# A change to a kernel

A Trainium2 kernel in raw Bass. Each change is traced through the code before it is run; then its result is given, and at the end why.

## The inputs

From the reference program:

~~~python
kernel_name = 'mk_conv_attn_hybrid_d2_conv_nchw256_r4_ddac19'
~~~

The reference program's inputs, by name, type and shape:

~~~text
x: float32 [4, 64, 56, 56]
L0_conv_w1c: float32 [32, 64]
L0_conv_b1c: float32 [32]
L0_conv_w2c: float32 [32, 64]
L0_conv_b2c: float32 [32]
L0_conv_w3c: float32 [64, 64]
L0_conv_b3c: float32 [64]
L0_conv_bn1_g: float32 [32]
L0_conv_bn1_b: float32 [32]
L0_conv_bn1_m: float32 [32]
L0_conv_bn1_v: float32 [32]
L0_conv_cw1: float32 [32, 32]
L0_conv_bn2_g: float32 [32]
L0_conv_bn2_b: float32 [32]
L0_conv_bn2_m: float32 [32]
L0_conv_bn2_v: float32 [32]
L0_conv_cw2: float32 [8, 32]
L0_conv_cw2_b: float32 [8]
L1_attn_att_w: float32 [192]
L1_attn_z_w: float32 [64, 128]
L1_attn_z_b: float32 [64]
L1_attn_r_w: float32 [64, 128]
L1_attn_r_b: float32 [64]
L1_attn_f_w: float32 [64, 128]
L1_attn_f_b: float32 [64]
L1_ffn_Wg: float32 [64, 8]
L1_ffn_bg: float32 [8]
L1_ffn_W1: float32 [8, 64, 256]
L1_ffn_b1: float32 [8, 256]
L1_ffn_W2: float32 [8, 256, 64]
L1_ffn_b2: float32 [8, 64]
~~~

## The kernel

This version passes the check below. Parts that the changes do not touch are left out, as marked.

~~~python
from contextlib import ExitStack
import numpy as np
import concourse.bass as bass
from concourse import mybir
F32 = mybir.dt.float32
F16 = mybir.dt.float16
ALU = mybir.AluOpType
ACT = mybir.ActivationFunctionType
AX = mybir.AxisListType
B, C, H, W = 4, 64, 56, 56
PIX = H * W
PAIRS = B // 2
K, PAD = 7, 3
# ... lines 14 to 17 left out
ROWS = 8
CH = ROWS * W
NCH = H // ROWS
STEPS = 2 * K
# ... lines 22 to 25 left out
BANK = 512
EPS = 1e-5
# ... lines 28 to 30 left out
    at, out = 0, {}
# ... lines 32 to 35 left out
CONV_COLS, CONV_N = columns([
# ... lines 37 to 42 left out
def conv_prepare(nc, x, consts, tok_c, cst, tok, x1, x2p, x3st, x3_dram, x3_sent):
    with ExitStack() as ctx:
        def sb(name, shape, dt=F32):
            return ctx.enter_context(nc.sbuf_tensor(name, shape, dt))
        def sem(name):
            return ctx.enter_context(nc.semaphore(name))
# ... lines 49 to 54 left out
        var = sb("cp_var", [128, PAIRS])
        rstd = sb("cp_rstd", [128, PAIRS])
# ... lines 57 to 60 left out
        psx = ctx.enter_context(nc.psum_tensor("cp_psx", [128, 2, 4, BANK], F32))
# ... lines 62 to 80 left out
        def mat(name, i=0, n=128):
            a = CONV_COLS[name][0] + i * n
            return cst[:, a:a + n]
        with nc.Block() as block:
# ... lines 85 to 106 left out
                def link(ins):
                    n[0] += 1
                    ins.then_inc(dve, 1)
                    v.wait_ge(dve, n[0])
                v.wait_ge(c_in, 16)
                v.tensor_copy(half[:, 0:1], vec("mhalf"))
                v.tensor_copy(half[:, 1:2], vec("mhalf"))
# ... lines 114 to 161 left out
            def _(act):
# ... lines 163 to 165 left out
                for k in range(NCH):
                    act.wait_ge(conv_done, k + 1)
                    ps = psx[:, k % 2, :, 0:CH]
                    rows = slice(PAD + k * ROWS, PAD + (k + 1) * ROWS)
# ... lines 170 to 200 left out
def conv_main(nc, x, cst, front, win, x3_dram, x3_sent, conv_out, tres_in, last_in):
    with ExitStack() as ctx:
        def sb(name, shape, dt=F32):
            return ctx.enter_context(nc.sbuf_tensor(name, shape, dt))
        def psum(name, shape):
            return ctx.enter_context(nc.psum_tensor(name, shape, F32))
        def sem(name):
            return ctx.enter_context(nc.semaphore(name))
# ... lines 209 to 212 left out
        hid = sb("cm_hid", [128, 2, B, CH])
# ... lines 214 to 250 left out
        LAST = STEPS - 1
# ... lines 252 to 254 left out
        def mat(name, n=128):
            a = CONV_COLS[name][0]
            return cst[:, a:a + n]
# ... lines 258 to 267 left out
        tres, xa = tokens_of_front(front), second_window(win)
        with nc.Block() as block:
# ... lines 270 to 382 left out
            def _(act):
# ... lines 384 to 394 left out
                def logits(s):
                    act.wait_ge(logit_done, s + 1)
                    act.activation(lg[:, s % RING, :], ps_lg[:, 0:CH], ACT.Identity,
                                   bias=lane_bias(s)).then_inc(logit_out, 1)
# ... lines 399 to 425 left out
                def widened(c):
# ... lines 427 to 429 left out
                    act.copy(rden[:, :], ps_lg[:, 0:CH]).then_inc(wide_out, 1)
# ... lines 431 to 450 left out
            def _(pe):
                def hidden(s):
# ... lines 453 to 456 left out
                    for q in range(n):
                        for b in range(B):
                            rows = slice(32 * b, 32 * b + 32)
# ... lines 460 to 463 left out
                def logits(s):
# ... lines 465 to 476 left out
                def rotate(c, turn):
                    pe.wait_ge(run_done, min(N, (c + 1) * STEPS + turn))
# ... lines 479 to 516 left out
TT = 128
NT = -(-PIX // TT)
LAST = PIX - (NT - 1) * TT
GROUP = 4
NG = -(-NT // GROUP)
E, HID = 8, 256
HT = E * HID // 128
EP = E // 2
# ... lines 525 to 531 stand in the diff
TVEC = {n: i for i, n in enumerate(["keep", "one", "wa", "wb", "wc", "bz", "br", "bf"])}
def tokens_of_front(front):
    return front[:, 0:PAIRS * PIX].rearrange("p (t n) -> p t n", t=PAIRS)
def second_window(win):
    return win[:, 1, :, :].rearrange("p s n -> p (s n)")[:, 0:PAIRS * PIX].rearrange("p (t n) -> p t n", t=PAIRS)
def columns_of(k):
    return slice(k * CH, (k + 1) * CH) if isinstance(k, int) else bass.ds(k * CH, CH)
def tile_tokens(n):
    return TT if n < NT - 1 else LAST
def group_tiles(g):
    return range(GROUP * g, min(NT, GROUP * (g + 1)))
def attention(nc, tok, tres, xa, xhat, xT, xs, vh, vl, wa, attn, tres_in, last_in, t1_dram, in_t, rden_dram):
    with ExitStack() as ctx:
        def sb(name, shape, dt=F32):
            return ctx.enter_context(nc.sbuf_tensor(name, shape, dt))
        def psum(name, shape):
            return ctx.enter_context(nc.psum_tensor(name, shape, F32))
        def sem(name):
            return ctx.enter_context(nc.semaphore(name))
# ... lines 551 to 555 left out
        DP, DN = 16, CH // 16
# ... lines 557 to 566 left out
        den = sb("at_den", [DP, DN])
        mean = sb("at_mean", [128, PAIRS, 2 * NT])
        var = sb("at_var", [128, PAIRS, 2 * NT])
        rstd = sb("at_rstd", [128, PAIRS, 2 * NT])
        mhalf = sb("at_mhalf", [128, 2 * NT])
        flat = attn[:, :, :].rearrange("p b n -> p (b n)")
        sq = [flat[:, t * NT * 128:(t + 1) * NT * 128].rearrange("p (n c) -> p n c", c=128) for t in range(PAIRS)]
# ... lines 574 to 584 left out
        turned_out = sem("at_turned_out")
        centred = sem("at_centred")
        squared = sem("at_squared")
        var_done = sem("at_var_done")
        mhalf_set = sem("at_mhalf_set")
        rstd_done = sem("at_rstd_done")
        normed = sem("at_normed")
        back = sem("at_back")
        back_out = sem("at_back_out")
# ... lines 594 to 597 left out
        spread = [sem(f"at_spread{t}") for t in range(PAIRS)]
# ... lines 599 to 618 left out
        def mat(name, i=0, n=128):
            a = TOK_COLS[name][0] + i * n
            return tok[:, a:a + n]
# ... lines 622 to 624 left out
        def tiles(s):
# ... lines 626 to 640 left out
        def back_bank(t, g):
            return ps_a if (t * NG + g) % 2 else ps_m[:, RB - 1, :]
        def first_bank(k):
            return ps_s[:, k % 4 // 2, k % 2, 0:CH]
        with nc.Block() as block:
# ... lines 646 to 695 left out
            def _(pe):
                def turn(t, g):
                    if t * NG + g >= 2:
                        pe.wait_ge(turned_out, t * NG + g - 1)
                    for n in group_tiles(g):
                        w = tile_tokens(n)
                        ins = pe.transpose(ps_m[0:w, (t * NG + g) % 2, (n % GROUP) * 128:(n % GROUP) * 128 + 128],
                                           tres[:, t, n * TT:n * TT + w], mat("ident"))
                    ins.then_inc(turned, 1)
                def turn_back(t, g):
                    if t * NG + g >= 2:
                        pe.wait_ge(back_out, t * NG + g - 1)
                    for n in group_tiles(g):
                        w = tile_tokens(n)
                        ins = pe.transpose(back_bank(t, g)[:, (n % GROUP) * TT:(n % GROUP) * TT + w],
                                           xT[0:w, t, n, :], mat("ident")[0:w, 0:w])
                    ins.then_inc(back, 1)
# ... lines 713 to 813 left out
            def _(act):
# ... lines 815 to 840 left out
                def turn_out(t, g):
                    tiles = group_tiles(g)
                    w = tile_tokens(tiles[-1])
                    act.wait_ge(turned, t * NG + g + 1)
                    act.copy(xT[0:w, t, tiles[0]:tiles[-1] + 1, :].rearrange("p n c -> p (n c)"),
                             ps_m[0:w, (t * NG + g) % 2, 0:128 * len(tiles)]).then_inc(turned_out, 1)
                def square(t):
                    act.wait_ge(centred, t + 1)
                    act.activation(sq[t], xT[:, t, :, :], ACT.Square).then_inc(squared, 1)
                def turn_back_out(t, g):
                    tiles = group_tiles(g)
                    n = sum(tile_tokens(a) for a in tiles)
                    act.wait_ge(back, t * NG + g + 1)
                    act.copy(xhat[:, t, tiles[0] * TT:tiles[0] * TT + n],
                             back_bank(t, g)[:, 0:n]).then_inc(back_out, 1)
                def first_half(t):
                    act.wait_ge(back_out, (t + 1) * NG)
                    act.activation(hi[t], xhat[:, t, :], ACT.Identity, bias=vec("one"),
                                   scale=vec("keep")).then_inc(hi_done, 1)
# ... lines 860 to 875 left out
            def _(v):
                n = [0]
                def link(ins):
                    n[0] += 1
                    ins.then_inc(chain, 1)
                    v.wait_ge(chain, n[0])
# ... lines 882 to 886 left out
                def rows(t):
                    return xT[:, t, :, :].rearrange("p n (i c) -> p (n i) c", i=2)
                def add(t):
# ... lines 890 to 894 left out
                def means(t):
                    v.wait_ge(turned_out, NG * (t + 1))
                    link(v.tensor_reduce(mean[:, t, :], rows(t), AX.X, ALU.add))
                    link(v.tensor_scalar(mean[:, t, :], mean[:, t, :], 1.0 / C, None, ALU.mult))
                def centre(t):
                    v.tensor_tensor(rows(t), rows(t), mean[:, t, :].unsqueeze(2).broadcast_to([128, 2 * NT, C]),
                                    ALU.subtract).then_inc(centred, 1)
                def variance(t):
                    v.wait_ge(squared, t + 1)
                    link(v.tensor_reduce(var[:, t, :], sq[t].rearrange("p n (i c) -> p (n i) c", i=2), AX.X, ALU.add))
                    v.tensor_scalar(var[:, t, :], var[:, t, :], 1.0 / C, EPS, ALU.mult, ALU.add).then_inc(var_done, 1)
                def normalize(t):
                    v.wait_ge(rstd_done, t + 1)
                    v.tensor_tensor(rows(t), rows(t), rstd[:, t, :].unsqueeze(2).broadcast_to([128, 2 * NT, C]),
                                    ALU.mult).then_inc(normed, 1)
                def second_half(t):
                    v.wait_ge(hi_done, t + 1)
                    v.scalar_tensor_tensor(out=lo[t], in0=xhat[:, t, :], scalar=vec("keep"), in1=hi[t],
                                           op0=ALU.mult, op1=ALU.subtract).then_inc(split, 1)
# ... lines 914 to 926 left out
                        ins = v.tensor_scalar(proj[part, i, 64 * d:64 * d + 64], mat("drop")[part, 0:64],
                                              vec("wc")[part], None, ALU.mult)
# ... lines 929 to 931 left out
                    v.tensor_copy(proj[part, i, 63:64], vec("wa")[part])
# ... lines 933 to 953 left out
                def invert(n):
                    v.wait_ge(gathered, (n + 1) * 32)
                    v.tensor_tensor(den[:, :], halves[:, 0, :], halves[:, 1, :], ALU.add).then_inc(den_summed, 1)
                    v.wait_ge(den_summed, n + 1)
                    v.reciprocal(den[:, :], den[:, :]).then_inc(inverted, 1)
                def multiply(m, k, n):
                    v.wait_ge(rden_in, (n + 1) * 16)
                    v.tensor_tensor(attn[:, m, columns_of(k)], attn[:, m, columns_of(k)], rden[:, :],
                                    ALU.mult).then_inc(divided, 1)
                def body(b, q, i, par):
                    step = (b, q) if isinstance(q, int) else None
                    for e in range(RO):
                        if b < B:
                            v.wait_ge(rough_done, i * RO + e + 1)
                            v.tensor_reduce(mpart[:, e // NCH, e % NCH:e % NCH + 1], ps_m[0:NORM, e % RB, 0:CH],
                                            AX.X, ALU.max).then_inc(rough_max, 1)
# ... lines 970 to 975 left out
                    if b < B:
                        v.wait_ge(rough_max, i * RO + RO)
                        v.tensor_reduce(mtop[:, :], mpart[:, :, :], AX.X, ALU.max).then_inc(top_done, 1)
# ... lines 979 to 991 left out
def gates_and_experts(nc, tok, ffn_c, wa, xhat, xT, attn, tres, in_t, t1_dram, out):
    with ExitStack() as ctx:
        def sb(name, shape, dt=F32):
            return ctx.enter_context(nc.sbuf_tensor(name, shape, dt))
        def sem(name):
            return ctx.enter_context(nc.semaphore(name))
        R = NT * 2
        NHB = 8
# ... lines 1000 to 1011 stand in the diff
        lg = sb("ge_lg", [128, R, E])
        eq = sb("ge_eq", [128, R, E])
        one1 = sb("ge_one1", [128, R, E])
        best = sb("ge_best", [128, 4, R])
        hid = sb("ge_hid", [128, NHB, CH])
        wide = sb("ge_wide", [128, CH])
        part = sb("ge_part", [128, EP, CH])
        total = sb("ge_total", [128, 2, CH])
        spread16 = sb("ge_spread16", [128, 2 * EP * 128], F16)
        ps = ctx.enter_context(nc.psum_tensor("ge_ps", [128, 8, BANK], F32))
        g3 = hid[:, 0:6, :].rearrange("p (g j) n -> p g j n", j=3)
        own = [attn[:, 2 * t:2 * t + 2, :].rearrange("p b n -> p (b n)") for t in range(PAIRS)]
        sq = [own[t][:, 0:NT * 128].rearrange("p (n c) -> p n c", c=128) for t in range(PAIRS)]
        own16 = [own[t].bitcast(F16).rearrange("p (b n) -> p b n", b=4) for t in range(PAIRS)]
# ... lines 1026 to 1035 stand in the diff
        used = sem("ge_used")
        dve = sem("ge_dve")
        wt_zero = sem("ge_wt_zero")
        cast = sem("ge_cast")
# ... lines 1040 to 1047 stand in the diff
        back = sem("ge_back")
        back_out = sem("ge_back_out")
        hi_done = sem("ge_hi_done")
        split = sem("ge_split")
# ... lines 1052 to 1058 left out
        w_out = sem("ge_w_out")
# ... lines 1060 to 1069 left out
        def mat(name, i=0, n=128):
            cols, tile = (FFN_COLS, ffn) if name in FFN_COLS else (TOK_COLS, tok)
            a = cols[name][0] + i * n
            return tile[:, a:a + n]
# ... lines 1074 to 1081 stand in the diff
        def order(ep):
            return [((2 * ep + a) * 2 + h, a, h) for h in range(2) for a in range(2)]
        def units(eng, body):
            for k in range(NCH):
# ... lines 1086 to 1092 left out
        with nc.Block() as block:
            @block.sync
            def _(sp):
                sp.dma_start(ffn[:, :], ffn_c).then_inc(ffn_in, 16)
                sp.dma_start(tres[:, 1, :], t1_dram[1]).then_inc(in_t[1], 16)
# ... lines 1098 to 1103 left out
                def body(b, k, u, before):
                    sp.wait_ge(res_done, u + 1)
                    i = b % 2
                    sp.dma_start(bass.AP(tensor=out.tensor, offset=b * C * PIX + k * CH, ap=[[PIX, C], [1, CH]]),
                                 tres[64 * i:64 * i + 64, b // 2, columns_of(k)]).then_inc(sent, 16)
# ... lines 1109 to 1111 left out
            def _(pe):
                def gate(t, k, j):
                    n = (t * NCH + k) * 3 + j
                    at = columns_of(k)
# ... lines 1116 to 1120 left out
                    for i in range(2):
                        ins = pe.matmul(ps[64 * i:64 * i + 64, n % 4, 0:CH], wa[:, j * C:(j + 1) * C],
                                        attn[:, 2 * t + i, at], start=False, stop=True, tile_position=(0, 64 * i))
                    ins.then_inc(gate_done, 1)
                def turn(t, g):
                    at, n = tokens_of(g)
                    pe.wait_ge(used, t * NCH + min(NCH, -(-(at + n) // CH)))
                    if g >= 2:
                        pe.wait_ge(turned_out, t * NG + g - 1)
                    elif t > 0:
# ... lines 1131 to 1146 stand in the diff
                    pe.wait_ge(back_out, (t + 1) * NG)
                    for n in range(NT):
                        w = tile_tokens(n)
                        ins = pe.matmul(ps_n[0:w, 1, 16 * n:16 * n + 16], xhat[:, t, n * TT:n * TT + w],
                                        mat("wg", 0, 2 * E), start=True, stop=True)
                    ins.then_inc(logits_done, 1)
                def turn_weights(t, g):
                    pe.wait_ge(w_done, t + 1)
                    if g >= 2:
                        pe.wait_ge(w_out, t * NG + g - 1)
                    for n in group_tiles(g):
                        w = tile_tokens(n)
                        ins = pe.transpose(ps_n[0:16, g % 2, n % GROUP * TT:n % GROUP * TT + w],
# ... lines 1160 to 1188 stand in the diff
                def outer(j, u, before):
                    ep = j // HP2
                    n, a, h = order(ep)[j % HP2]
                    if j % HP2 == 0 and (before or ep >= 2):
                        pe.wait_ge(part_done, u * EP + ep - 1)
                    pe.wait_ge(gelu_done, u * HT + j + 1)
                    ins = pe.matmul(ps_o[64 * a:64 * a + 64, ep % 2, 0:CH], mat("w2", n, C), hid[:, j % NHB, :],
# ... lines 1196 to 1198 left out
                def weights(b, k, u, ep):
                    if ep >= 1 or not (isinstance(u, int) and u == 0):
                        pe.wait_ge(wide_out, u * EP + ep)
                    s = (b % 2) * EP + ep
                    pe.matmul(ps_w[:, 0:CH], spread16[:, s * 128:(s + 1) * 128], wt[:, b // 2, columns_of(k)],
                              start=True, stop=True).then_inc(wide_done, 1)
# ... lines 1205 to 1224 stand in the diff
                            hidden(j)
                        if first % HP2 == 0 and first > 0:
                            weights(b, k, u, first // HP2 - 1)
                        elif first == 0 and before:
                            weights(*before, u - 1, EP - 1)
                        for j in group:
                            if j >= HP2:
                                outer(j - HP2, u, before)
                            elif before:
# ... lines 1234 to 1240 stand in the diff
                    i = b % 2
                    pe.wait_ge(sum_done, u * 3 + 3)
                    pe.matmul(ps_t[64 * i:64 * i + 64, 0:CH], mat("fold", 0, C), total[:, 1, :], start=True,
                              stop=True, tile_position=(0, 64 * i)).then_inc(total_done, 1)
                pe.wait_ge(cast, 2)
                pe.wait_ge(w1l_done, 1)
                pe.wait_ge(tanh_done, 3 * NB)
# ... lines 1248 to 1253 left out
            def _(act):
                def tanh(t, k, j):
                    g = t * NCH + k
                    act.wait_ge(gate_done, 3 * g + j + 1)
                    if j == 0 and g >= 2:
                        act.wait_ge(used, g - 1)
                    act.activation(g3[:, g % 2, j, :], ps[:, (3 * g + j) % 4, 0:CH], ACT.Tanh,
                                   bias=vec("bz") if j == 0 else hb[:, j - 1:j],
# ... lines 1262 to 1278 stand in the diff
                def weight_exp(t):
                    act.wait_ge(diff_done, t + 1)
                    act.activation(best[:, 2, :], best[:, 1, :], ACT.Exp).then_inc(exp_done, 1)
                def weights_half(t, g):
# ... lines 1283 to 1322 stand in the diff
                def body(b, k, u, before):
                    for j in range(HT):
                        n = order(j // HP2)[j % HP2][0]
# ... lines 1326 to 1334 stand in the diff
            @block.vector
            def _(v):
                n_dve = [0]
                def link(ins):
                    n_dve[0] += 1
                    ins.then_inc(dve, 1)
                    v.wait_ge(dve, n_dve[0])
                def residual_of_gates(t, k):
                    g = t * NCH + k
                    at = columns_of(k)
                    z, r, f = (g3[:, g % 2, j, :] for j in range(3))
                    v.wait_ge(in_t[t], 16)
                    v.wait_ge(tanh_done, 3 * (g + 1))
                    v.scalar_tensor_tensor(out=r, in0=r, scalar=1.0, in1=xhat[:, t, at], op0=ALU.add, op1=ALU.mult)
                    link(v.scalar_tensor_tensor(out=f, in0=f, scalar=1.0, in1=z, op0=ALU.add, op1=ALU.mult))
# ... lines 1350 to 1369 stand in the diff
                    v.tensor_tensor(lo[t], xhat[:, t, :], hi[t], ALU.subtract).then_inc(split, 1)
                def biased(t):
                    v.wait_ge(logits_done, t + 1)
                    for a, w in ((0, NT - 1), (NT - 1, NT)):
                        p = TT if a == 0 else LAST
                        bg = mat("bg", 0, 2 * E)[0:p].unsqueeze(1).broadcast_to([p, w - a, 2 * E])
                        ins = v.tensor_tensor(lg[0:p, 2 * a:2 * w, :].rearrange("p (n i) e -> p n (i e)", i=2),
                                              ps_n[0:p, 1, 16 * a:16 * w].rearrange("p (n c) -> p n c", c=16),
                                              bg, ALU.add)
                    link(ins)
# ... lines 1380 to 1388 left out
                def first_expert():
                    largest(0, one1[:, :, :])
                    link(v.scalar_tensor_tensor(out=lg[:, :, :], in0=one1[:, :, :], scalar=-3.0e38, in1=lg[:, :, :],
                                                op0=ALU.mult, op1=ALU.add))
                def second_expert():
                    largest(1, eq[:, :, :])
                    v.tensor_tensor(best[:, 1, :], best[:, 1, :], best[:, 0, :], ALU.subtract).then_inc(diff_done, 1)
                def weights(t):
# ... lines 1397 to 1401 left out
                    link(v.tensor_tensor(eq[:, :, :], eq[:, :, :], wide_best(1), ALU.mult))
                    v.tensor_tensor(lg[:, :, :], one1[:, :, :], eq[:, :, :], ALU.add).then_inc(w_done, 1)
                def weights_out(t, g):
                    at, n = tokens_of(g)
                    v.wait_ge(w_half, t * NG + g + 1)
                    v.tensor_tensor(wt[32:48, t, at:at + n], ps_n[0:16, g % 2, 0:n], wt[0:16, t, at:at + n],
                                    ALU.subtract).then_inc(w_out, 1)
# ... lines 1409 to 1460 stand in the diff
                        if before or ep >= 1:
                            v.wait_ge(part_done, u * EP + ep)
                        v.tensor_copy(wide[:, :], ps_w[:, 0:CH]).then_inc(wide_out, 1)
                        v.wait_ge(o_done, u * EP + ep + 1)
                        v.wait_ge(wide_out, u * EP + ep + 1)
                        if ep == 1 and before:
# ... lines 1467 to 1469 left out
                        v.scalar_tensor_tensor(out=part[:, ep, :], in0=ps_o[:, ep % 2, 0:CH], scalar=mat("b2", ep, 1),
                                               in1=wide[:, :], op0=ALU.add,
                                               op1=ALU.mult).then_inc(part_done, 1)
                        if b == 0:
                            aside(k, ep)
                def residual(b, k, u):
                    i = b % 2
                    at = tres[64 * i:64 * i + 64, b // 2, columns_of(k)]
                    v.wait_ge(total_done, u + 1)
                    v.tensor_tensor(at, at, ps_t[64 * i:64 * i + 64, 0:CH], ALU.add).then_inc(res_done, 1)
                units(v, body)
# ... lines 1481 to 1508 stand in the diff
    tok = np.zeros((128, TOK_N), f)
    ffn = np.zeros((128, FFN_N), f)
    def put(name, a, i=0):
        cols, out = (FFN_COLS, ffn) if name in FFN_COLS else (TOK_COLS, tok)
# ... lines 1513 to 1518 stand in the diff
    put("drop", np.tile(drop, (2, 2)))
    for j, n in enumerate(("z", "r", "f")):
        g = w[f"L1_attn_{n}_w"]
# ... lines 1522 to 1524 left out
        put("wx", m.reshape(128, 128), j)
        put("wa", np.ascontiguousarray(g[:, C:].T), j)
    den = np.zeros((128, 128), f)
    den[C - 1] = den[2 * C - 1] = 1.0
    put("den", den)
    put("fold", np.tile(np.eye(C, dtype=f), (2, 1)))
    put("w1", np.tile(w["L1_ffn_W1"].transpose(1, 0, 2).reshape(C, E * HID), (2, 1)))
# ... lines 1532 to 1538 left out
    put("bg", np.tile(w["L1_ffn_bg"], (128, 2)))
    put("rank", np.tile(np.arange(E, 0, -1, dtype=f), (128, 2)))
# ... lines 1541 to 1550 left out
    v[:, TVEC["wa"]] = np.tile(a[:C], 2)
# ... lines 1552 to 1557 left out
def build(nc, x, conv_c, tok_c, ffn_c, out):
# ... lines 1559 to 1562 left out
    with ExitStack() as whole:
        def sb(name, shape):
            return whole.enter_context(nc.sbuf_tensor(name, shape, F32))
        def sems(name, n):
            return [whole.enter_context(nc.semaphore(f"{name}{i}")) for i in range(n)]
# ... lines 1568 to 1570 left out
        wa = sb("wa", [128, 3 * C])
# ... lines 1572 to 1581 left out
        tres = tokens_of_front(front)
        xT = win_flat[:, 0:PAIRS * NT * 128].rearrange("p (t n c) -> p t n c", t=PAIRS, c=128)
        xhat = second_window(win)
# ... lines 1585 to 1590 left out
def conv_constants(w):
    f = np.float32
    out = np.zeros((128, CONV_N), f)
    def put(name, a, i=0):
        at = CONV_COLS[name][0] + i * a.shape[1]
        out[:, at:at + a.shape[1]] = a
# ... lines 1597 to 1617 left out
    eye = np.eye(128, dtype=f)
# ... lines 1619 to 1622 left out
    for turn in (1, 2):
        put(f"rot{turn}", np.array([[float(p == (b, (q + turn) % NQ, h)) for b, q, h in lanes] for p in lanes], f))
    put("tap_sum_all", np.tile(np.eye(32, dtype=f), (4, 4)))
    b3 = w["L0_conv_b3c"].reshape(NH, 2, 4)
    rows = {n: np.tile(w["L0_conv_" + s], B) for n, s in
# ... lines 1628 to 1630 left out
        rows[n] = np.broadcast_to(b3[:, s].T, (B, 4, NH)).reshape(128)
    rows["cw2b"] = np.tile(w["L0_conv_cw2_b"], 16)
# ... lines 1633 to 1651 left out
~~~

## The check

Each version is built for the chip and then run in the instruction-level simulator with its race detector on. The run must end, and the outputs must be finite and agree with the reference within bounds. A version can fail by a data race, a semaphore race, a deadlock, NaN or inf, wrong values, a read of memory that it has not written, or a refusal by the build. The simulator fills memory that was never written with NaN and refuses most reads of bytes that still belong to an earlier tile. The race detector takes semaphore waits and drains, with what follows from them, as order. Queue order serves between TensorE's matmuls and transposes, except in the row-tile case below; on another engine it does not order a compute instruction's write after an earlier compute instruction's read, whatever the distance. It also counts as data races, when nothing orders them, two engines on one PSUM bank and 32-partition quadrant, reads included; two matmuls from different row tiles of one tiling mode into one bank and quadrant; and two Pool instructions in which different Q7 cores both read or both write the same 16 partitions, the cores being counted from each operand's start partition. A wait on an engine's compute instruction covers its earlier compute instructions. Most reads of SBUF or PSUM bytes last written under another tensor's name are refused, padding included.

## Change 1, to the kernel above

~~~diff
--- before.py
+++ after.py
@@ -525,7 +525,7 @@
 BACK = 13
 NORM = 112
 TOK_COLS, TOK_N = columns([
-    ("ident", 128), ("drop", 128), ("wx", 3 * 128), ("wa", 3 * C), ("den", 128), ("fold", C), ("tvec", 12)])
+    ("ident", 128), ("centre", 128), ("drop", 128), ("wx", 3 * 128), ("wa", 3 * C), ("den", 128), ("fold", C), ("tvec", 12)])
 FFN_COLS, FFN_N = columns([
     ("w1", E * HID), ("w2", HT * C), ("b1", HT), ("b2", EP), ("wg", 2 * E), ("bg", 2 * E), ("rank", 2 * E),
     ("spread", 2 * EP * 128)])
@@ -1000,12 +1000,13 @@
         NB = PAIRS * NCH
         UNITS = B * NCH
         HP2 = HT // EP
+        WIDE_AT = 5
+        TURN_D, BACK_D = 2, 5
         ffn = sb("ffn", [128, FFN_N])
         w1h = sb("w1h", [128, E * HID], F16)
         w1l = sb("w1l", [128, E * HID], F16)
         wt = sb("wt", [128, PAIRS, PIX], F16)
         hb = sb("ge_hb", [128, 2])
-        mean = sb("ge_mean", [128, R])
         var = sb("ge_var", [128, R])
         rstd = sb("ge_rstd", [128, R])
         mhalf = sb("ge_mhalf", [128, R])
@@ -1026,10 +1027,14 @@
         hi = [own16[t][:, 2, :] for t in range(PAIRS)]
         lo = [own16[t][:, 3, :] for t in range(PAIRS)]
         ps_o, ps_w, ps_t, ps_n = ps[:, 2:4], ps[:, 4], ps[:, 5], ps[:, 6:8]
-        def hidden_banks(b):
-            return (0, 1) if b == 0 else (0, 1, 6, 7)
-        def hidden_bank(b, j):
-            return hidden_banks(b)[j % len(hidden_banks(b))]
+        def narrow(b, k):
+            return b == 0 and k < WIDE_AT
+        def hidden_banks(b, k):
+            return (0, 1) if narrow(b, k) else (0, 1, 6, 7)
+        def hidden_bank(b, k, j):
+            return hidden_banks(b, k)[j % len(hidden_banks(b, k))]
+        def back_bank(t, g):
+            return ps[:, 4 + g % 2] if t == 0 else ps_n[:, g % 2]
         ffn_in = sem("ge_ffn_in")
         gate_done = sem("ge_gate_done")
         tanh_done = sem("ge_tanh_done")
@@ -1040,8 +1045,6 @@
         w1l_done = sem("ge_w1l_done")
         turned = sem("ge_turned")
         turned_out = sem("ge_turned_out")
-        centred = sem("ge_centred")
-        squared = sem("ge_squared")
         var_done = sem("ge_var_done")
         rstd_done = sem("ge_rstd_done")
         normed = sem("ge_normed")
@@ -1074,8 +1077,10 @@
         def vec(name):
             a = TOK_COLS["tvec"][0] + TVEC[name]
             return tok[:, a:a + 1]
-        def rows(t):
-            return xT[:, t, :, :].rearrange("p n (i c) -> p (n i) c", i=2)
+        def group_rows(g):
+            return tile_tokens(group_tiles(g)[-1])
+        def rows_of(g):
+            return slice(2 * GROUP * g, min(R, 2 * GROUP * (g + 1)))
         def tokens_of(g):
             tiles = group_tiles(g)
             return tiles[0] * TT, sum(tile_tokens(n) for n in tiles)
@@ -1131,16 +1136,16 @@
                         pe.wait_ge(w_out, t * NG)
                     for n in group_tiles(g):
                         w = tile_tokens(n)
-                        ins = pe.transpose(ps_n[0:w, g % 2, (n % GROUP) * 128:(n % GROUP) * 128 + 128],
-                                           tres[:, t, n * TT:n * TT + w], mat("ident"))
+                        ins = pe.matmul(ps_n[0:w, g % 2, (n % GROUP) * 128:(n % GROUP) * 128 + 128],
+                                        tres[:, t, n * TT:n * TT + w], mat("centre"), start=True, stop=True)
                     ins.then_inc(turned, 1)
                 def turn_back(t, g):
-                    pe.wait_ge(normed, t + 1)
+                    pe.wait_ge(normed, t * NG + g + 1)
                     if g >= 2:
                         pe.wait_ge(back_out, t * NG + g - 1)
                     for n in group_tiles(g):
                         w = tile_tokens(n)
-                        ins = pe.transpose(ps_n[:, g % 2, (n % GROUP) * TT:(n % GROUP) * TT + w],
+                        ins = pe.transpose(back_bank(t, g)[:, (n % GROUP) * TT:(n % GROUP) * TT + w],
                                            xT[0:w, t, n, :], mat("ident")[0:w, 0:w])
                     ins.then_inc(back, 1)
                 def logits(t):
@@ -1160,29 +1165,26 @@
                                            lg[0:w, 2 * n:2 * n + 2, :].rearrange("p r e -> p (r e)"),
                                            mat("ident")[0:w, 0:w])
                     ins.then_inc(w_turned, 1)
-                for k in range(NCH):
+                for i in range(NB):
                     for j in range(3):
-                        gate(0, k, j)
-                    if k >= 2:
-                        turn(0, k - 2)
-                for i in range(3 * NCH):
-                    gate(1, i // 3, i % 3)
-                    if i < 2:
-                        turn(0, NG - 2 + i)
-                    if BACK <= i < BACK + NG:
-                        turn_back(0, i - BACK)
-                pe.wait_ge(ffn_in, 16)
-                logits(0)
+                        gate(*divmod(i, NCH), j)
+                    if 0 <= i - TURN_D < NG:
+                        turn(0, i - TURN_D)
+                    if 0 <= i - BACK_D < NG:
+                        turn_back(0, i - BACK_D)
+                    if i == BACK_D + NG:
+                        pe.wait_ge(ffn_in, 16)
+                        logits(0)
                 for g in range(NG):
                     turn_weights(0, g)
                 def aside(k, j):
                     if k == 0 and j % 2 == 0 and j // 2 < NG:
                         turn(1, j // 2)
-                    if k == 3 and j % 2 == 0 and j // 2 < NG:
+                    if k == 2 and j % 2 == 0 and j // 2 < NG:
                         turn_back(1, j // 2)
-                    if (k, j) == (4, 0):
+                    if (k, j) == (3, 0):
                         logits(1)
-                    for at, groups in (((5, 10), (0, 1)), ((6, 0), (2, 3)), ((6, 6), (4, 5)), ((6, 10), (6,))):
+                    for at, groups in (((4, 2), (0, 1)), ((4, 6), (2, 3)), ((4, 10), (4, 5)), ((4, 14), (6,))):
                         if (k, j) == at:
                             for g in groups:
                                 turn_weights(1, g)
@@ -1205,20 +1207,20 @@
                 def body(b, k, u, before):
                     def hidden(j):
                         n = order(j // HP2)[j % HP2][0]
-                        behind = len(hidden_banks(b))
-                        if b == 1 and isinstance(k, int) and j < 4:
+                        behind = len(hidden_banks(b, k))
+                        if b == 0 and k == WIDE_AT and j < 4:
                             behind = 2
                         if before or j >= behind:
                             pe.wait_ge(gelu_done, u * HT + j - behind + 1)
                         for h, w in enumerate((w1h, w1l)):
-                            ins = pe.matmul(ps[:, hidden_bank(b, j), 0:CH], w[:, n * 128:(n + 1) * 128],
+                            ins = pe.matmul(ps[:, hidden_bank(b, k, j), 0:CH], w[:, n * 128:(n + 1) * 128],
                                             own16[b // 2][:, b % 2, columns_of(k)], start=(h == 0), stop=(h == 1))
                         ins.then_inc(h_done, 1)
                     if b % 2 == 0 and isinstance(k, int) and k == 0:
                         pe.wait_ge(stacked[b // 2], 64)
-                    if b < 2 and isinstance(k, int) and k == 0:
-                        pe.wait_ge(w_out, (b + 1) * NG)
-                    size = 2 if b == 0 else HP2
+                    if b == 0 and k in (0, WIDE_AT):
+                        pe.wait_ge(w_out, NG if k == 0 else 2 * NG)
+                    size = 2 if narrow(b, k) else HP2
                     for first in range(0, HT, size):
                         group = range(first, first + size)
                         for j in group:
@@ -1234,7 +1236,7 @@
                                 outer(HT - HP2 + j, u - 1, True)
                         if HP2 + 2 in group and before:
                             fold(before[0], u - 1)
-                        if b == 0:
+                        if narrow(b, k):
                             for j in group:
                                 aside(k, j)
                 def fold(b, u):
@@ -1262,17 +1264,17 @@
                                    scale=1.0 if j == 0 else 0.5).then_inc(tanh_done, 1)
                 def turn_out(t, g):
                     tiles = group_tiles(g)
-                    w = tile_tokens(tiles[-1])
+                    w = group_rows(g)
+                    here = slice(tiles[0], tiles[-1] + 1)
+                    bank = ps_n[0:w, g % 2, 0:128 * len(tiles)]
                     act.wait_ge(turned, t * NG + g + 1)
-                    act.copy(xT[0:w, t, tiles[0]:tiles[-1] + 1, :].rearrange("p n c -> p (n c)"),
-                             ps_n[0:w, g % 2, 0:128 * len(tiles)]).then_inc(turned_out, 1)
-                def square(t):
-                    act.wait_ge(centred, t + 1)
-                    act.activation(sq[t], xT[:, t, :, :], ACT.Square).then_inc(squared, 1)
+                    act.copy(xT[0:w, t, here, :].rearrange("p n c -> p (n c)"), bank)
+                    act.activation(sq[t][0:w, here, :].rearrange("p n c -> p (n c)"), bank,
+                                   ACT.Square).then_inc(turned_out, 1)
                 def turn_back_out(t, g):
                     at, n = tokens_of(g)
                     act.wait_ge(back, t * NG + g + 1)
-                    act.copy(xhat[:, t, at:at + n], ps_n[:, g % 2, 0:n]).then_inc(back_out, 1)
+                    act.copy(xhat[:, t, at:at + n], back_bank(t, g)[:, 0:n]).then_inc(back_out, 1)
                 def first_half(t):
                     act.wait_ge(back_out, (t + 1) * NG)
                     act.copy(hi[t], xhat[:, t, :]).then_inc(hi_done, 1)
@@ -1283,40 +1285,35 @@
                     at, n = tokens_of(g)
                     act.wait_ge(w_turned, t * NG + g + 1)
                     act.copy(wt[0:16, t, at:at + n], ps_n[0:16, g % 2, 0:n]).then_inc(w_half, 1)
-                act.wait_ge(ffn_in, 16)
-                act.copy(w1h[:, :], mat("w1", 0, E * HID)).then_inc(cast, 1)
-                act.copy(spread16[:, :], mat("spread", 0, 2 * EP * 128)).then_inc(cast, 1)
                 act.wait_ge(dve, 1)
-                for k in range(NCH):
+                for i in range(NB):
                     for j in range(3):
-                        tanh(0, k, j)
-                    if k >= 2:
-                        turn_out(0, k - 2)
-                for i in range(3 * NCH):
-                    tanh(1, i // 3, i % 3)
-                    if i < 2:
-                        turn_out(0, NG - 2 + i)
-                    if i == 5:
-                        square(0)
-                    if BACK <= i < BACK + NG:
-                        turn_back_out(0, i - BACK)
-                first_half(0)
+                        tanh(*divmod(i, NCH), j)
+                    if 0 <= i - TURN_D < NG:
+                        turn_out(0, i - TURN_D)
+                    if 0 <= i - BACK_D < NG:
+                        turn_back_out(0, i - BACK_D)
+                    if i == 3:
+                        act.wait_ge(ffn_in, 16)
+                        act.copy(w1h[:, :], mat("w1", 0, E * HID)).then_inc(cast, 1)
+                    if i == 4:
+                        act.copy(spread16[:, :], mat("spread", 0, 2 * EP * 128)).then_inc(cast, 1)
+                    if i == BACK_D + NG:
+                        first_half(0)
                 weight_exp(0)
-                act.wait_ge(wt_zero, 1)
+                act.wait_ge(wt_zero, 2)
                 for g in range(NG):
                     weights_half(0, g)
                 def aside(k, j):
                     if k == 0 and j % 2 == 1 and j // 2 < NG:
                         turn_out(1, j // 2)
-                    if (k, j) == (1, 11):
-                        square(1)
-                    if k == 3 and j % 2 == 1 and j // 2 < NG:
+                    if k == 2 and j % 2 == 1 and j // 2 < NG:
                         turn_back_out(1, j // 2)
-                    if (k, j) == (4, 1):
+                    if (k, j) == (3, 1):
                         first_half(1)
-                    if (k, j) == (5, 3):
+                    if (k, j) == (3, 13):
                         weight_exp(1)
-                    for at, groups in (((5, 11), (0, 1)), ((6, 1), (2, 3)), ((6, 7), (4, 5)), ((6, 11), (6,))):
+                    for at, groups in (((4, 3), (0, 1)), ((4, 7), (2, 3)), ((4, 11), (4, 5)), ((4, 15), (6,))):
                         if (k, j) == at:
                             for g in groups:
                                 weights_half(1, g)
@@ -1326,9 +1323,9 @@
                         act.wait_ge(h_done, u * HT + j + 1)
                         if before or j >= NHB:
                             act.wait_ge(o_done, u * EP + j // HP2 - 1)
-                        act.activation(hid[:, j % NHB, :], ps[:, hidden_bank(b, j), 0:CH], ACT.Gelu,
+                        act.activation(hid[:, j % NHB, :], ps[:, hidden_bank(b, k, j), 0:CH], ACT.Gelu,
                                        bias=mat("b1", n, 1)).then_inc(gelu_done, 1)
-                        if b == 0:
+                        if narrow(b, k):
                             aside(k, j)
                 act.wait_ge(used, NB)
                 units(act, body)
@@ -1350,20 +1347,19 @@
                     link(v.tensor_tensor(r, r, f, ALU.add))
                     v.scalar_tensor_tensor(out=tres[:, t, at], in0=r, scalar=0.5, in1=tres[:, t, at],
                                            op0=ALU.mult, op1=ALU.add).then_inc(used, 1)
-                def means(t):
-                    v.wait_ge(turned_out, NG * (t + 1))
-                    link(v.tensor_reduce(mean[:, :], rows(t), AX.X, ALU.add))
-                    link(v.tensor_scalar(mean[:, :], mean[:, :], 1.0 / C, None, ALU.mult))
-                def centre(t):
-                    v.tensor_tensor(rows(t), rows(t), mean[:, :].unsqueeze(2).broadcast_to([128, R, C]),
-                                    ALU.subtract).then_inc(centred, 1)
-                def variance(t):
-                    v.wait_ge(squared, t + 1)
-                    link(v.tensor_reduce(var[:, :], sq[t].rearrange("p n (i c) -> p (n i) c", i=2), AX.X, ALU.add))
-                    v.tensor_scalar(var[:, :], var[:, :], 1.0 / C, EPS, ALU.mult, ALU.add).then_inc(var_done, 1)
-                def normalize(t):
-                    v.wait_ge(rstd_done, t + 1)
-                    v.tensor_tensor(rows(t), rows(t), rstd[:, :].unsqueeze(2).broadcast_to([128, R, C]),
+                def by_row(tile, g):
+                    tiles = group_tiles(g)
+                    return tile[0:group_rows(g), tiles[0]:tiles[-1] + 1, :].rearrange("p n (i c) -> p (n i) c", i=2)
+                def variance(t, g):
+                    w = group_rows(g)
+                    v.wait_ge(turned_out, t * NG + g + 1)
+                    link(v.tensor_reduce(var[0:w, rows_of(g)], by_row(sq[t], g), AX.X, ALU.add))
+                    v.tensor_scalar(var[0:w, rows_of(g)], var[0:w, rows_of(g)], 1.0 / C, EPS, ALU.mult,
+                                    ALU.add).then_inc(var_done, 1)
+                def normalize(t, g):
+                    at = by_row(xT[:, t, :, :], g)
+                    v.wait_ge(rstd_done, t * NG + g + 1)
+                    v.tensor_tensor(at, at, rstd[0:group_rows(g), rows_of(g)].unsqueeze(2).broadcast_to(list(at.shape)),
                                     ALU.mult).then_inc(normed, 1)
                 def second_half(t):
                     v.wait_ge(hi_done, t + 1)
@@ -1409,52 +1405,46 @@
                 a = TOK_COLS["tvec"][0] + TVEC["br"]
                 link(v.tensor_scalar(hb[:, :], tok[:, a:a + 2], 0.5, None, ALU.mult))
                 v.memset(lg[:, :, :], 0.0)
-                for t in range(PAIRS):
-                    v.memset(xT[LAST:128, t, NT - 1, :], 0.0)
-                for k in range(NCH):
-                    residual_of_gates(0, k)
-                    if k == 2:
+                for i in range(NB):
+                    residual_of_gates(*divmod(i, NCH))
+                    if 0 <= i - TURN_D < NG:
+                        variance(0, i - TURN_D)
+                    if 0 <= i - TURN_D - 1 < NG:
+                        normalize(0, i - TURN_D - 1)
+                    if i == 5:
                         v.wait_ge(cast, 1)
                         v.tensor_tensor(w1l[:, :], mat("w1", 0, E * HID), w1h[:, :], ALU.subtract).then_inc(w1l_done, 1)
-                residual_of_gates(1, 0)
-                means(0)
-                centre(0)
-                residual_of_gates(1, 1)
-                variance(0)
-                residual_of_gates(1, 2)
-                normalize(0)
-                for k in range(3, NCH):
-                    residual_of_gates(1, k)
-                biased(0)
-                first_expert()
+                    if i == BACK_D + NG:
+                        biased(0)
+                        first_expert()
                 second_expert()
                 weights(0)
-                v.wait_ge(wt_zero, 1)
+                v.wait_ge(wt_zero, 2)
                 for g in range(NG):
                     weights_out(0, g)
                 def aside(k, ep):
-                    if (k, ep) == (0, 3):
-                        means(1)
-                    if (k, ep) == (1, 0):
-                        centre(1)
-                    if (k, ep) == (1, 2):
-                        variance(1)
-                    if (k, ep) == (2, 2):
-                        normalize(1)
+                    for at, groups in (((0, 1), (0, 1)), ((0, 2), (2, 3)), ((0, 3), (4, 5)), ((1, 0), (6,))):
+                        if (k, ep) == at:
+                            for g in groups:
+                                variance(1, g)
+                    for at, groups in (((1, 0), (0, 1)), ((1, 1), (2, 3)), ((1, 2), (4, 5)), ((1, 3), (6,))):
+                        if (k, ep) == at:
+                            for g in groups:
+                                normalize(1, g)
+                    if (k, ep) == (3, 0):
+                        biased(1)
+                    if (k, ep) == (3, 1):
+                        first_expert()
+                    if (k, ep) == (3, 2):
+                        second_expert()
                     if (k, ep) == (3, 3):
-                        biased(1)
-                    if (k, ep) == (4, 0):
-                        second_half(1)
-                    if (k, ep) == (4, 1):
-                        first_expert()
-                    if (k, ep) == (4, 2):
-                        second_expert()
-                    if (k, ep) == (5, 0):
                         weights(1)
-                    for at, groups in (((5, 2), (0, 1)), ((5, 3), (2, 3)), ((6, 1), (4, 5)), ((6, 2), (6,))):
+                    for at, groups in (((4, 0), (0, 1)), ((4, 1), (2, 3)), ((4, 2), (4, 5)), ((4, 3), (6,))):
                         if (k, ep) == at:
                             for g in groups:
                                 weights_out(1, g)
+                    if (k, ep) == (5, 0):
+                        second_half(1)
                 def body(b, k, u, before):
                     for ep in range(EP):
                         v.wait_ge(wide_done, u * EP + ep + 1)
@@ -1481,28 +1471,41 @@
                 residual(B - 1, NCH - 1, UNITS - 1)
             @block.gpsimd
             def _(pool):
-                def root(t):
-                    pool.wait_ge(var_done, t + 1)
-                    pool.tensor_tensor(rstd[:, :], var[:, :], mhalf[:, :], ALU.pow).then_inc(rstd_done, 1)
+                def root(t, g):
+                    w = group_rows(g)
+                    pool.wait_ge(var_done, t * NG + g + 1)
+                    pool.tensor_tensor(rstd[0:w, rows_of(g)], var[0:w, rows_of(g)], mhalf[0:w, rows_of(g)],
+                                       ALU.pow).then_inc(rstd_done, 1)
+                pool.memset(mhalf[:, :], -0.5).then_inc(wt_zero, 1)
+                pool.wait_ge(wt_zero, 1)
+                for g in range(NG):
+                    root(0, g)
                 pool.memset(wt[:, :, :], 0.0).then_inc(wt_zero, 1)
-                pool.memset(mhalf[:, :], -0.5).then_inc(wt_zero, 1)
                 pool.wait_ge(wt_zero, 2)
-                root(0)
                 pool.wait_ge(hi_done, 1)
                 pool.tensor_tensor(lo[0], xhat[:, 0, :], hi[0], ALU.subtract).then_inc(split, 1)
                 def body(b, k, u, before):
+                    if b == 0 and k == 1:
+                        root(1, NG - 1)
                     pool.wait_ge(part_done, u * EP + 2)
                     pool.tensor_tensor(total[:, 0, :], part[:, 0, :], part[:, 1, :], ALU.add).then_inc(sum_done, 1)
+                    if b == 0 and k == 0:
+                        root(1, 0)
+                        root(1, 1)
                     pool.wait_ge(part_done, u * EP + 3)
                     pool.wait_ge(sum_done, u * 3 + 1)
                     pool.tensor_tensor(total[:, 0, :], total[:, 0, :], part[:, 2, :], ALU.add).then_inc(sum_done, 1)
+                    if b == 0 and k == 0:
+                        root(1, 2)
+                        root(1, 3)
                     pool.wait_ge(part_done, u * EP + 4)
                     pool.wait_ge(sum_done, u * 3 + 2)
                     if before:
                         pool.wait_ge(total_done, u)
                     pool.tensor_tensor(total[:, 1, :], total[:, 0, :], part[:, 3, :], ALU.add).then_inc(sum_done, 1)
-                    if b == 0 and k == 1:
-                        root(1)
+                    if b == 0 and k == 0:
+                        root(1, 4)
+                        root(1, 5)
                 units(pool, body)
 def token_constants(w):
     f = np.float32
@@ -1513,6 +1516,7 @@
         at = cols[name][0] + i * a.shape[1]
         out[:a.shape[0], at:at + a.shape[1]] = a
     put("ident", np.eye(128, dtype=f))
+    put("centre", np.kron(np.eye(2, dtype=f), np.eye(C, dtype=f) - f(1.0 / C)))
     drop = np.eye(C, dtype=f)
     drop[C - 1, :] = -1.0
     drop[C - 1, C - 1] = 0.0
~~~

### Trace

1. Hunks in order.
   - TOK_COLS gains "centre" (128 columns).
   - New WIDE_AT = 5, TURN_D = 2, BACK_D = 5; `mean` goes.
   - hidden_banks takes (b, k): two banks for b == 0, k < 5, else banks 0, 1, 6, 7. back_bank(0, g) is bank 4 + g % 2.
   - Semaphores centred and squared go; group_rows and rows_of arrive.
   - PE: turn becomes a matmul with "centre"; turn_back waits per group; first loop is over 14 units; the asides move earlier; the wait on w_out moves to k in (0, 5) of b = 0.
   - Act: turn_out copies and squares from PSUM; casts move into the loop; asides move.
   - DVE: variance and normalize per group; asides move, weights_out(1, 6) to (4, 3).
   - Pool: root per group, mhalf memset first.
   - Host: the "centre" matrix is put.

2. Arithmetic of centring. NT = 25, LAST = 64, NG = 7, NCH = 7, NB = 14. The matmul gives tres.T @ kron(I2, I − 1/64), so each token's channels lose their mean. The matrix is symmetric. Sum of squares times 1/C plus EPS gives the variance. Values are right.

3. Does squaring overwrite attn before the gates read it? sq[0] group g covers flat columns 512g to 512g+511. Group 0 is written after `turned` 1, issued by PE after gate(0, 2); gates 0 and 1 had read columns 0:896 of both halves. Group 4 ends at 2560, after gate(0, 6). Group 6 reaches 3072:3200, crossing into the second batch, after all pair-0 gates. The Trainium skill's TensorE page says matmuls start and complete in program order, so `turned` covers the gate reads. Closed.

4. Does turn_back_out(0, g) overwrite xhat too early? It writes 512g to 512g+511 at i = g+5. `normed` g+1 follows residual g+3 on DVE, which has read up to 448(g+4): 1792 for g = 0, 3136 for g = 3. Closed by `pe.wait_ge(normed, t * NG + g + 1)` and then `back`.

5. Last group rows. The memset of xT[64:128, t, 24] is removed. by_row takes 0:64 for g = 6, root takes 0:64 with rows 48:50, turn_back reads xT[0:w]. None reads the unwritten rows. sq[t] columns 3136:3200 overlap hi[t], but first_half waits back_out for all seven groups, which follows variance(t, 6). Closed.

6. Banks 4 and 5 for turn_back(0, g): reuse by the same parity waits back_out. logits(0) waits back_out 7 before the later weights writes to bank 4. Closed. The two Act reads in turn_out carry one increment on the second; it covers the first.

7. First-phase progress. PE at i = 4 runs turn(0, 2), waiting used ≥ ceil(1536/448) = 4. DVE reaches residual 3 after variance(0, 0), whose turned_out 1 comes at i = 2. normalize(0, g) at i = g+3 needs the Pool root, which waits only var_done. logits(0) at i = 12 waits back_out 7, given by Act at i = 11. wt_zero reaches 1, waited, then 2. No cycle here.

8. Second phase, k = 3. Act stops after gelu 13 in weight_exp(1) for diff_done 2, from DVE (3, 2). That needs outers 8..11. PE in group (14, 15): hidden(15) waits gelu_done 16u+14, meaning gelu 13 done, which it is. Outers 10 and 11 follow. It progresses.

9. turn_weights(1, 4) and (1, 5) at (4, 10) need w_out 10 and 11; DVE (4, 1) brings it to 7+4 = 11, and outers 4..7 were issued by first = 10. turn_weights(1, 6) at (4, 14) needs w_out 12; DVE (4, 2) brings 13, with outers 8..11 issued by group first = 14, before that aside. These progress.

10. Does w_out reach 14 before PE needs it? PE at k = 5 runs
   `if b == 0 and k in (0, WIDE_AT):` / `pe.wait_ge(w_out, NG if k == 0 else 2 * NG)`, so it waits w_out ≥ 14 ahead of its `for first` loop. Increments: 7 for pair 0; pair 1 groups 0..5 at (4, 0), (4, 1), (4, 2) make 13. The 14th is weights_out(1, 6) in DVE's aside at (4, 3), at the end of the ep = 3 trip. That trip starts with the wait for wide_done u*EP + ep + 1 = 4*4 + 3 + 1 = 20.

11. Who gives wide_done 20? Only weights(b, k, u, 3). In PE's unit 4, `first % HP2 == 0 and first > 0` with HP2 = 4 issues ep 0, 1, 2 at first = 4, 8, 12. The last is issued by `elif first == 0 and before:` / `weights(*before, u - 1, EP - 1)`, inside unit 5's loop. The outers 12..15 for o_done 20 are likewise `outer(HT - HP2 + j, u - 1, True)` of unit 5. Both come after the wait of step 10. PE waits for w_out 14; DVE waits for wide_done 20 behind PE. That is a cycle.

12. Can an omitted line break it? The DVE wait, the weights call and the PE wait are printed; units only iterates bodies. In the earlier version the last weights_out was at (6, 2), an ep whose weights and outers PE issues in its own unit; at ep = 3 this no longer holds. The earlier ep = 3 aside normalize(1, 6) at (1, 3) is awaited only at (2, 12), after first = 0, so it passes.

13. SBUF: "centre" adds 512 B per partition and `mean` gives back 200 B in this phase; the total cannot be formed from the printed lines.

14. Forecast: the data orderings traced close, the tightest being sq over attn, held by `turned`. The cycle of steps 10 and 11 is met on every schedule at unit 5, with w_out at 13 and wide_done at 19. The run should stop there.

Verdict before the run: it deadlocks (chance of passing: 4 in 100).

### Result

The version deadlocked.

~~~text
DeadlockException: Deadlock detected!
simulate(): machine quiescent with 5 timeline(s) still parked — deadlock:
  Core 0: PE waits for DVE, DVE waits for PE.
  The program has branches, so an instruction said to be still to come may never run.
  Core 0: PE is stuck at I-15531 (EventSemaphore, just before kernel.py:1216): ge_w_out (Sem214) is 13 and must be >= 14. DVE I-18791 (TensorTensor, kernel.py:1403) would add 1, but comes 4 instructions after I-18784, where DVE is stuck.
  Core 0: DVE is stuck at I-18784 (EventSemaphore, just before kernel.py:1453): ge_wide_done (Sem218) is 19 and must be >= 20. PE I-15544 (Matmult, kernel.py:1205) would add 1, but comes 9 instructions after I-15531, where PE is stuck; 44 more instructions would add to it.
  Core 0: SP is stuck at I-14428 (DMACopy, kernel.py:1107): ge_split (Sem205) is 1 and must be >= 2. DVE I-18800 (TensorTensor, kernel.py:1366) would add 1, but comes 9 instructions after I-18784, where DVE is stuck.
  Core 0: PL is stuck at I-19369 (EventSemaphore, just before kernel.py:1505): ge_part_done (Sem220) is 19 and must be >= 20. DVE I-18789 (TensorScalarPtr, kernel.py:1460) would add 1, but comes 3 instructions after I-18784, where DVE is stuck; 44 more instructions would add to it.
  Core 0: ACT is stuck at I-17523 (EventSemaphore, just before kernel.py:1326): ge_h_done (Sem215) is 80 and must be >= 81. PE I-15533 (Matmult, kernel.py:1216) would add 1, but comes 2 instructions after I-15531, where PE is stuck; 175 more instructions would add to it.
~~~

## Trying a fix

Steps 10 and 11 found this: PE waits at `ge_w_out` 13 of 14, DVE at `ge_wide_done` 19 of 20. The fourteenth increment must come from a trip fed inside unit 4: move group 6 to (4, 2). The other printed ep = 3 asides are awaited late enough.

~~~diff
--- before.py
+++ after.py
@@ -1440,5 +1440,5 @@
                     if (k, ep) == (3, 3):
                         weights(1)
-                    for at, groups in (((4, 0), (0, 1)), ((4, 1), (2, 3)), ((4, 2), (4, 5)), ((4, 3), (6,))):
+                    for at, groups in (((4, 0), (0, 1)), ((4, 1), (2, 3)), ((4, 2), (4, 5, 6))):
                         if (k, ep) == at:
                             for g in groups:
~~~

DVE at (4, 2) needs w_half 14 from Act at (4, 15). Its `turn_weights(1, 6)` needs only w_out 12, which group 4 gives earlier in the same aside, and hidden(15) is issued before it. So w_out reaches 14 without unit 5. The risk is a fault after unit 5 that the deadlock hid, such as the first use of banks 6 and 7; that wait on w_out 14 still covers their readers. Chance of passing: 87 in 100.

The patched version passed the check.

The passing run confirms that the cycle is gone; it was not run on a chip. The patch cures the fault. It gives up group 6's own ep trip: DVE's (4, 2) aside now waits for Act's (4, 15), where (4, 11) sufficed. "must come from a trip fed inside unit 4" is too strong: the code shows `WIDE_AT = 6` as another place to mend, untried. In the forecast, "Its `turn_weights(1, 6)`" is PE's work.

## Why change 1 failed

The rule is that an awaited increment may not depend on work which the waiting engine issues only after that wait. It comes from the code and the message. Before the change the last `weights_out` stood at (6, 2), an ep fed by PE's own unit 6, and PE's wait came at `b == 1`, `k == 0`. A chip would hang too (not run): the Trainium skill's page on debugging hangs lists unsatisfiable semaphore waits as a cause.

The trace in hindsight. The forecast was right. Steps 10 and 11 decided it, and their counts match the message. Recounted without change: `used` 4 in step 7, `gelu_done` 16u+14 in step 8, and `w_out` 11, 12 and 13 in step 9. The result bears out step 12, which found no way for a left-out line to break the cycle. It also bears out the progress claims of steps 7 to 9, since `ge_h_done` reached 80, five whole units of 16, and PE had come to the wait at the head of unit 5. The deadlocked run stopped before the output was complete; the value and ordering claims of steps 2 to 6 agree with the pass of the patched version. Step 13 left the space total open; the build accepted the kernel.

To carry over. When work is moved between slots of a software-pipelined loop, check for each awaited increment whether its slot depends on something the waiting engine issues only after the wait, for instance in its next iteration. Here the last ep of a unit was such a slot.
